# A change to a kernel

A Trainium2 kernel in raw Bass. Each change is traced through the code before it is run; then its result is given, and at the end why.

## The inputs

The reference program's inputs, by name, type and shape:

~~~text
x: float32 [2, 512, 128]
ctx_1024: float32 [2, 77, 128]
L0_xattn_W_q: float32 [128, 1024]
L0_xattn_W_kv: float32 [128, 2048]
L0_xattn_W_out: float32 [1024, 128]
L0_xattn_ln_gamma: float32 [128]
L0_xattn_ln_beta: float32 [128]
L0_ffn_Wg: float32 [128, 8]
L0_ffn_bg: float32 [8]
L0_ffn_W1: float32 [8, 128, 512]
L0_ffn_b1: float32 [8, 512]
L0_ffn_W3: float32 [8, 128, 512]
L0_ffn_b3: float32 [8, 512]
L0_ffn_W2: float32 [8, 512, 128]
L0_ffn_b2: float32 [8, 128]
~~~

## The kernel

This version passes the check below. Parts that the changes do not touch are left out, as marked.

~~~python
from contextlib import ExitStack
import concourse.bass as bass
from concourse import mybir
F32 = mybir.dt.float32
F32R = mybir.dt.float32r
F16 = mybir.dt.float16
I32 = mybir.dt.int32
U32 = mybir.dt.uint32
ALU = mybir.AluOpType
ACT = mybir.ActivationFunctionType
AX = mybir.AxisListType
P = 128
BANK = 512
EPS = 1e-5
HALF_ROOT = -0.5
E_BASE = 2.718281828459045
ROUND_128 = 1.5 * 2.0 ** 30
def build(nc, x, ctx_in, w_q, w_kv, w_out, gamma, beta, w_g, b_g, w_1, b_1, w_3, b_3, w_2, b_2, out):
    B, S, D = x.shape
    M = ctx_in.shape[1]
    INNER = w_q.shape[1]
    DH = 64
    H = INNER // DH
    PAIRS = H // 2
    E = w_1.shape[0]
    FF = w_1.shape[2]
    FC = FF // P
    T = B * S // P
    TB = S // P
    HM = H * M
    CH = -(-HM // P)
    N = B * S
    SCALE = DH ** -0.5
    assert D == P and TB * P == BANK and E == 8
    ctx = ExitStack()
    with ctx:
        def sb(name, shape, dt=F32):
            return ctx.enter_context(nc.sbuf_tensor(name, shape, dt))
        def sem(name):
            return ctx.enter_context(nc.semaphore(name))
        psum = ctx.enter_context(nc.psum_tensor("psum", [P, 8, BANK], F32))
        NT = (2 * N - E) // P + E
        K = 2
        PAD_ROW = N
        ROWS = 2 * N + P
        groups = [range(0, TB), range(TB, TB + 2), range(TB + 2, T - 1), range(T - 1, T)]
        ident = sb("ident", [P, P])
        neg_half = sb("neg_half", [P, T])
        euler = sb("euler", [P, T, E])
        x_sb = sb("x_sb", [P, T, P])
        ctx_sb = sb("ctx_sb", [M, B, P])
        wg_sb = sb("wg_sb", [P, E])
        bg_sb = sb("bg_sb", [P, E])
        early = sb("early", [P, 4 * INNER + PAIRS * P + 4 * PAIRS * B * M])
        taken = [0]
        def early_part(n):
            taken[0] += n
            return early[:, taken[0] - n:taken[0]]
# ... lines 59 to 63 left out
        vT = early_part(PAIRS * B * M).rearrange("p (a m) -> p a m", a=PAIRS)
        voT = early_part(B * HM).rearrange("p (b n) -> p b n", b=B)
        b13 = early[:, 0:2 * E * FF].rearrange("p (a e f) -> p a e f", a=2, e=E)
        b2 = early[:, 2 * E * FF:2 * E * FF + E * P].rearrange("p (e d) -> p e d", e=E)
        VECS = 2
        vec_rows = sb("vec_rows", [VECS, P])
        vecs = sb("vecs", [P, VECS])
        gamma_sb = vecs[:, VECS - 2:VECS - 1]
        beta_sb = vecs[:, VECS - 1:VECS]
        ctxT = sb("ctxT", [P, B * M])
        g_hi = sb("g_hi", [P, B, HM], F32R)
        g_lo = sb("g_lo", [P, B, HM], F32R)
        vo = sb("vo", [P, B, CH, P])
        stats = sb("stats", [P, T, 6])
        mv = sb("mv", [P, T, 2])
        rstd = sb("rstd", [P, T])
        xn = sb("xn", [P, T, P])
        xnT = sb("xnT", [P, T, P])
        xn_hi = sb("xn_hi", [P, T, P], F32R)
        xn_lo = sb("xn_lo", [P, T, P], F32R)
        NP_ = 4
        prob = sb("prob", [P, NP_, HM])
        probT = sb("probT", [P, 2, CH, P])
        negmax = sb("negmax", [P, T, H])
        rowsum = sb("rowsum", [P, T, H])
        x2 = sb("x2", [P, T, P])
        xf = sb("xf", [P, T, P])
        xfT = sb("xfT", [P, TB * P])
        iota_e = sb("iota_e", [P, E])
# ... lines 93 to 103 left out
        top_v = sb("top_v", [P, T, E])
# ... lines 105 to 112 left out
        perm = sb("perm", [P, T, K, P], F16)
# ... lines 114 to 125 left out
        eid = sb("eid", [1, NT], I32)
        shifted = sb("shifted", [P, T, E])
        expo = sb("expo", [P, T, E])
        zsum = sb("zsum", [P, T])
        den = sb("den", [P, T])
        gate_w = sb("gate_w", [P, T, K])
        w13 = sb("w13", [P, E, 2, FF])
        w2 = sb("w2", [P, E, FC, P])
        y_back = sb("y_back", [P, K, T, P])
        xf_dram = nc.dram_tensor("xf_scratch", [ROWS, P], F32, kind="Internal")
        y_dram = nc.dram_tensor("y_scratch", [ROWS + NT * P, P], F32, kind="Internal")
        GR = 4
        prob_room = prob[:, :, :].rearrange("p n c -> p (n c)")
        pre = prob_room[:, 0:3 * 2 * FF].rearrange("p (n a f) -> p n a f", n=3, a=2)
        silu = prob_room[:, 3 * 2 * FF:4 * 2 * FF].rearrange("p (n f) -> p n f", n=2)
        probT_room = probT[:, :, :, :].rearrange("p n c d -> p (n c d)")
        h = probT_room[:, 0:2 * FF].rearrange("p (n f) -> p n f", n=2)
        hT = probT_room[:, 2 * FF:4 * FF].rearrange("p (n c d) -> p n c d", n=2, c=FC)
        xt = probT_room[:, 4 * FF:4 * FF + 2 * P].rearrange("p (n d) -> p n d", n=2)
        xg = xnT[:, 0:GR, :]
        y_sb = xnT[:, GR:2 * GR, :]
        ld = {n: sem("ld_" + n) for n in ("x0", "x1", "ctx", "wq", "wk", "wv", "wout", "router", "vecs", "experts", "bias")}
        ident_ok = sem("ident_ok")
        ident_z = sem("ident_z")
        const_ok = sem("const_ok")
        pre_mm = sem("pre_mm")
        pre_act = sem("pre_act")
        pre_dve = sem("pre_dve")
        ln_stat = sem("ln_stat")
        ln_mv = sem("ln_mv")
# ... lines 156 to 168 left out
        G = len(groups)
# ... lines 170 to 175 left out
        rk_read = sem("rk_read")
        perm_ok = sem("perm_ok")
        hit_ok = sem("hit_ok")
        idx_mm = sem("idx_mm")
        idx_ok = sem("idx_ok")
        eid_ok = sem("eid_ok")
        row_ok = sem("row_ok")
        r_dve = sem("r_dve")
        zero_ok = sem("zero_ok")
        ones_ok = sem("ones_ok")
        xf_st = sem("xf_st")
        xg_ok = [sem(f"xg_ok{n}") for n in range(GR)]
        y_st = [sem(f"y_st{n}") for n in range(GR)]
        xt_mm = sem("xt_mm")
        xt_ok = sem("xt_ok")
        up_mm = sem("up_mm")
        pre_ok = sem("pre_ok")
        silu_ok = sem("silu_ok")
        h_ok = sem("h_ok")
        ht_mm = sem("ht_mm")
        ht_ok = sem("ht_ok")
        y_mm = sem("y_mm")
        y_ok = sem("y_ok")
        shift_ok = sem("shift_ok")
        expo_ok = sem("expo_ok")
        back = [sem(f"back{n}") for n in range(B)]
        half_sum = sem("half_sum")
        o_ok = sem("o_ok")
        stored = sem("stored")
        PER = BANK // (B * M)
        kv_groups = [range(i, min(i + PER, PAIRS)) for i in range(0, PAIRS, PER)]
        h_groups = [(par, g) for g in kv_groups for par in range(2)]
        def head_cols(a, par, g):
            return a[:, :, (par * PAIRS + g.start) * M:(par * PAIRS + g.stop) * M]
        def bank_heads(bank, g):
            return bank[:, 0:len(g) * B * M].rearrange("p (b n) -> p b n", b=B)
# ... lines 212 to 216 left out
        PB = 8
        def empties(n, who):
            return sum(who in emptied_by[k] for k, _ in plan[:n + 1])
        place = {key: n for n, key in enumerate(plan)}
        EARLY_VO = 2
        LEAD = 4
        LAG_T = 3
# ... lines 224 to 235 left out
        OWN = {("voT", 4): 3, ("voT", 5): 4}
        bank_of, before, rotation = {}, {}, [7, 6]
# ... lines 238 to 242 left out
        XFT_BANK = [0, 2, 0, 2]
        LG_BANK = [1, 3, 1, 3]
        RANK_BANK, IDX_BANK = 4, 5
        def y_bank(t):
            return psum[:, IDX_BANK, 0:P] if t == T - 2 else stage_bank(("y", t))[:, 0:P]
        OUT_PARTS = [slice(0, 2), slice(2, 4), slice(4, 6), slice(6, 8)]
        assert T == 8
        def stage_bank(key):
            return psum[:, bank_of[key], :]
        def rows(c):
            return min(P, HM - c * P)
        block = ctx.enter_context(nc.Block())
        @block.sync
        def _(sp):
            x_v = x.rearrange("b (t p) d -> p (b t) d", p=P)
            sp.dma_start(x_sb[:, 0:TB, :], x_v[:, 0:TB, :]).then_inc(ld["x0"], 16)
            sp.dma_start(wkv_sb[:, 0:INNER], w_kv[:, 0:INNER]).then_inc(ld["wk"], 16)
            row = 0
            for src in (gamma.rearrange("(o p) -> o p", o=1), beta.rearrange("(o p) -> o p", o=1)):
                sp.dma_start(vec_rows[row:row + src.shape[0], :], src).then_inc(ld["vecs"], 16)
                row += src.shape[0]
            sp.dma_start(wkv_sb[:, INNER:2 * INNER], w_kv[:, INNER:2 * INNER]).then_inc(ld["wv"], 16)
            sp.dma_start(wout_sb, w_out.rearrange("(c p) d -> p c d", p=P)).then_inc(ld["wout"], 16)
            sp.dma_start(wg_sb[:, :], w_g[:, :]).then_inc(ld["router"], 16)
            sp.dma_start(bg_sb[:, :], b_g.partition_broadcast(P)).then_inc(ld["router"], 16)
            for e in range(E):
                sp.dma_start(w13[:, e, 0, :], w_1[e:e + 1, :, :].rearrange("a k n -> (a k) n")).then_inc(ld["experts"], 16)
                sp.dma_start(w13[:, e, 1, :], w_3[e:e + 1, :, :].rearrange("a k n -> (a k) n")).then_inc(ld["experts"], 16)
                sp.dma_start(w2[:, e, :, :], w_2[e:e + 1, :, :].rearrange("a (c k) n -> k (a c) n", k=P)).then_inc(ld["experts"], 16)
            sp.wait_ge(zero_ok, 1)
            sp.dma_start(xf_dram[PAD_ROW:PAD_ROW + P, :], zero_rows[:, :]).then_inc(xf_st, 16)
            sp.wait_ge(st_free, slot[("vo", len(vo_groups) - 1)] + 1)
            for a, src in enumerate((b_1, b_3)):
                sp.dma_start(early[:, a * E * FF:(a + 1) * E * FF],
                             src.rearrange("e f -> (e f)").partition_broadcast(P)).then_inc(ld["bias"], 16)
            sp.dma_start(early[:, 2 * E * FF:2 * E * FF + E * P],
                         b_2.rearrange("e d -> (e d)").partition_broadcast(P)).then_inc(ld["bias"], 16)
            for n, g in enumerate(groups):
                sp.wait_ge(ln_out, 2 * T + g.stop)
                for k in range(K):
                    row = k * (N + P) + g.start * P
                    sp.dma_start(xf_dram[row:row + len(g) * P, :].rearrange("(t p) d -> p t d", p=P),
                                 xf[:, g.start:g.stop, :]).then_inc(xf_st, 16)
            for s in range(GR):
                sp.wait_ge(y_st[s], 16 * len(range(s, NT, GR)))
            for b in range(B):
                for k in range(K):
                    row = k * (N + P) + b * BANK
                    sp.dma_start(y_back[:, k, b * TB:(b + 1) * TB, :],
                                 y_dram[row:row + BANK, :].rearrange("(t p) d -> p t d", p=P)).then_inc(back[b], 16)
            out_v = out.rearrange("b (t p) d -> p (b t) d", p=P)
            for n, tiles in enumerate(OUT_PARTS):
                sp.wait_ge(o_ok, tiles.stop)
                sp.dma_start(out_v[:, tiles, :], xn[:, tiles, :]).then_inc(stored, 16)
            sp.wait_ge(stored, 16 * len(OUT_PARTS))
        @block.gpsimd
        def _(pool):
            pool.memset(ident[:, :], 0.0).then_inc(ident_z, 1)
            pool.wait_ge(ident_z, 1)
            pool.affine_select(out=ident[:, :], in_=ident[:, :], compare_op=ALU.not_equal, fill=1.0,
                               base=0, pattern=[[-1, P]], channel_multiplier=1).then_inc(ident_ok, 1)
            pool.memset(neg_half[:, :], HALF_ROOT).then_inc(const_ok, 1)
            pool.memset(lower[:, :, :], 1.0).then_inc(const_ok, 1)
            pool.memset(before_me[:, :], 1.0).then_inc(const_ok, 1)
            pool.memset(count_init[:, :], 0.0).then_inc(const_ok, 1)
            pool.memset(zero_rows[:, :], 0.0).then_inc(zero_ok, 1)
            def other_constants():
                pool.wait_ge(const_ok, 4)
                pool.affine_select(out=lower[:, :, :], in_=lower[:, :, :], compare_op=ALU.is_gt, fill=0.0,
                                   base=0, pattern=[[1, E], [-1, E]], channel_multiplier=0).then_inc(const_ok, 1)
                pool.affine_select(out=before_me[:, :], in_=before_me[:, :], compare_op=ALU.is_gt, fill=0.0,
                                   base=0, pattern=[[1, P]], channel_multiplier=-1).then_inc(const_ok, 1)
                pool.memset(count_init[0:1, T * E:(T + 1) * E], 63.5).then_inc(const_ok, 1)
                pool.memset(ones[:, :], 1.0).then_inc(const_ok, 1)
                pool.memset(euler[:, :, :], E_BASE).then_inc(const_ok, 1)
                pool.iota(iota_e[:, :], pattern=[[1, E]], base=0, channel_multiplier=0,
                          allow_small_or_imprecise_dtypes=True).then_inc(const_ok, 1)
                pool.iota(iota_j[:, :], pattern=[[P, NT]], base=0, channel_multiplier=0,
                          allow_small_or_imprecise_dtypes=True).then_inc(const_ok, 1)
                pool.iota(iota_pad[:, :], pattern=[[P, NT]], base=ROWS - PAD_ROW, channel_multiplier=0,
                          allow_small_or_imprecise_dtypes=True).then_inc(const_ok, 1)
                pool.iota(iota_q[:, :], pattern=[[1, P]], base=0, channel_multiplier=0,
                          allow_small_or_imprecise_dtypes=True).then_inc(const_ok, 1)
                pool.iota(row_base[:, :], pattern=[[0, 1]], base=PAD_ROW, channel_multiplier=1,
                          allow_small_or_imprecise_dtypes=True).then_inc(const_ok, 1)
                pool.iota(row_of[:, :, :], pattern=[[P, T], [N + P, K]], base=-PAD_ROW, channel_multiplier=1,
                          allow_small_or_imprecise_dtypes=True).then_inc(const_ok, 1)
            def rstd_step(n):
                tiles = slice(norms[n].start, norms[n].stop)
                pool.wait_ge(ln_mv, normed_by[n])
                pool.tensor_scalar(rstd[:, tiles], mv[:, tiles, 1], EPS, None, ALU.add).then_inc(ln_pool, 1)
                pool.wait_ge(ln_pool, 2 * n + 1)
                pool.tensor_tensor(rstd[:, tiles], rstd[:, tiles], neg_half[:, tiles], ALU.pow).then_inc(ln_pool, 1)
            for n in range(4):
                rstd_step(n)
                if n == 0:
                    other_constants()
            def add_x(t):
                pool.wait_ge(st_free, slot[("y", t)] + 1)
                pool.tensor_tensor(x2[:, t, :], x_sb[:, t, :], xf[:, t, :], ALU.add).then_inc(x2_ok, 1)
            for t in range(T):
                if t >= LAG_T:
# ... lines 345 to 352 left out
                if t == 0:
                    second = slice(TB, T)
                    pool.wait_ge(st_free, slot[("xnT", 2)] + 1)
                    pool.tensor_scalar(xn_hi[:, second, :], xnT[:, second, :], 1.0, 1.0, ALU.mult, ALU.mult).then_inc(xn_split, 1)
                    pool.wait_ge(xn_split, 1)
                    pool.tensor_tensor(xn_lo[:, second, :], xnT[:, second, :], xn_hi[:, second, :].bitcast(F32),
                                       ALU.subtract).then_inc(xn_ok[2], 1)
            add_x(T - LAG_T)
            for n in range(5, 4 + G):
                rstd_step(n)
            def gather(j):
                if j == 0:
                    pool.wait_ge(idx_ok, 1)
                    pool.wait_ge(xf_st, 16 * (1 + K * G))
                elif j >= GR:
                    pool.wait_ge(xt_mm, j - GR + 1)
                pool.indirect_dma_start(xg[:, j % GR, :], None, xf_dram[:, :],
                                        bass.IndirectOffsetOnAxis(ap=idx[:, j:j + 1], axis=0)).then_inc(xg_ok[j % GR], 16)
            def scatter(j):
                pool.wait_ge(y_ok, j + 1)
                if j == 0:
                    pool.wait_ge(row_ok, 1)
                pool.indirect_dma_start(y_dram[:, :], bass.IndirectOffsetOnAxis(ap=out_row[:, j:j + 1], axis=0),
                                        y_sb[:, j % GR, :], None).then_inc(y_st[j % GR], 16)
            for j in range(GR):
                gather(j)
            pool.wait_ge(shift_ok, 1)
            pool.tensor_tensor(expo[:, :, :], euler[:, :, :], shifted[:, :, :], ALU.pow).then_inc(expo_ok, 1)
            for j in range(NT):
                scatter(j)
                if j + GR < NT:
                    gather(j + GR)
        @block.scalar
        def _(act):
            act.dma_start(ctx_sb[:, :, :], ctx_in.rearrange("b m d -> m b d")).then_inc(ld["ctx"], 16)
            act.dma_start(x_sb[:, TB:T, :], x.rearrange("b (t p) d -> p (b t) d", p=P)[:, TB:T, :]).then_inc(ld["x1"], 16)
            act.dma_start(wq_sb, w_q[:, :]).then_inc(ld["wq"], 16)
            def empty_xnT(n, bank):
                tiles = slice(xn_tiles[n].start, xn_tiles[n].stop)
                for dst in (xn_hi, xnT) if n < 2 else (xnT,):
                    ins = act.activation(dst[:, tiles, :], bank[:, 0:len(xn_tiles[n]) * P].rearrange("p (a d) -> p a d", d=P),
                                         ACT.Identity, scale=gamma_sb, bias=beta_sb)
                return ins
            for n, (kind, i) in enumerate(plan):
                bank = psum[:, n % PB, :]
                act.wait_ge(pre_mm, n + 1)
                if kind == "ctxT":
                    ins = act.activation(ctxT[:, :], bank[:, 0:B * M], ACT.Copy)
                elif kind == "vecs":
                    ins = act.activation(vecs[:, :], bank[:, 0:VECS], ACT.Copy)
                elif kind == "wqT":
                    ins = act.activation(wqT[:, 4 * i:4 * i + 4, :], bank.rearrange("p (a d) -> p a d", d=P), ACT.Copy)
                elif kind == "kT":
# ... lines 406 to 416 left out
            def empty_stage(key, dst, src):
                act.wait_ge(st_mm, slot[key] + 1)
                act.activation(dst, src, ACT.Copy).then_inc(st_free, 1)
            def empty_xfT(n):
                g = groups[n]
                act.wait_ge(xft_mm, n + 1)
                act.activation(xfT[:, 0:len(g) * P], psum[:, XFT_BANK[n], 0:len(g) * P], ACT.Copy).then_inc(xft_ok, 1)
            def exps(t):
                act.wait_ge(s_sub, t + 1)
                act.activation(prob[:, t % NP_, :], prob[:, t % NP_, :], ACT.Exp).then_inc(s_exp, 1)
# ... lines 427 to 435 left out
            def empty_chunks(key, g, dst):
                full = [c for c in g if rows(c) == P]
                src = stage_bank(key).rearrange("p (a d) -> p a d", d=P)
                ins = act.activation(dst[:, full[0]:full[-1] + 1, :], src[:, 0:len(full), :], ACT.Copy)
                if len(full) < len(g):
                    c = g[-1]
                    ins = act.activation(dst[0:rows(c), c, :], src[0:rows(c), len(full), :], ACT.Copy)
                ins.then_inc(st_free, 1)
            act.wait_ge(st_mm, slot[("xnT", 2)] + 1)
            empty_xnT(2, stage_bank(("xnT", 2))).then_inc(st_free, 1)
            for i, (b, g) in enumerate(vo_groups):
                act.wait_ge(st_mm, slot[("vo", i)] + 1)
# ... lines 448 to 450 left out
            for t in range(T):
                for i, g in enumerate(pt_groups):
                    act.wait_ge(st_mm, slot[("pT", t, i)] + 1)
                    if i == 0 and t >= 2:
                        act.wait_ge(st_mm, slot[("y", t - 2)] + 1)
                    empty_chunks(("pT", t, i), g, probT[:, t % 2])
                if t + LAG_T < T:
                    exps(t + LAG_T)
                if t < T - 2:
                    empty_stage(("y", t), xf[:, t, :], stage_bank(("y", t))[:, 0:P])
                if t == T - LAG_T:
                    empty_xfT(0)
                if t == T - LAG_T - 1:
                    act.preload_act_table(ACT.Silu)
            for n in range(1, G):
                empty_xfT(n)
            def expert_xT(j):
                act.wait_ge(xt_mm, j + 1)
                if j >= 2:
                    act.wait_ge(up_mm, j - 1)
                act.activation(xt[:, j % 2, :], psum[:, 6, 0:P], ACT.Copy).then_inc(xt_ok, 1)
            expert_xT(0)
            for j in range(NT + 1):
                if j + 1 < NT:
                    expert_xT(j + 1)
                if j < NT:
                    act.wait_ge(pre_ok, j + 1)
                    if j >= 2:
                        act.wait_ge(h_ok, j - 1)
                    act.activation(silu[:, j % 2, :], pre[:, j % 3, 0, :], ACT.Silu).then_inc(silu_ok, 1)
                if j >= 1:
                    act.wait_ge(ht_mm, j)
# ... lines 483 to 487 left out
        def _(dve):
            def copy_bank(n, kind, i):
                bank = psum[:, n % PB, :]
                dve.wait_ge(pre_mm, n + 1)
                par, g = h_groups[i]
                dve.wait_ge(pre_act, empties(n, "a"))
                dve.scalar_tensor_tensor(
                    out=head_cols(g_lo, par, g), in0=bank_heads(bank, g), scalar=SCALE,
                    in1=head_cols(g_hi, par, g).bitcast(F32), op0=ALU.mult, op1=ALU.subtract).then_inc(pre_dve, 1)
            stat = [0]
            def ln_stats(src, tiles):
                for t in tiles:
                    dve.bn_stats(stats[:, t, :], src[:, t, :]).then_inc(ln_stat, 1)
                    stat[0] += 1
                for k, t in enumerate(tiles):
                    dve.wait_ge(ln_stat, stat[0] - len(tiles) + k + 1)
                    dve.bn_aggr(mv[:, t, :], stats[:, t, :]).then_inc(ln_mv, 1)
            def ln_apply(n, src, dst):
                dve.wait_ge(ln_pool, 2 * n + 2)
                for t in norms[n]:
                    dve.tensor_scalar(dst[:, t, :], src[:, t, :], mv[:, t, 0:1], rstd[:, t:t + 1],
                                      ALU.subtract, ALU.mult).then_inc(ln_out, 1)
            dve.wait_ge(ld["x0"], 16)
            ln_stats(x_sb, halves[0])
# ... lines 512 to 518 left out
            for n, (kind, i) in enumerate(plan):
                if kind == "g":
                    copy_bank(n, kind, i)
                elif kind == "xnT":
# ... lines 523 to 527 left out
                    dve.tensor_tensor(xn_lo[:, tiles, :], xnT[:, tiles, :], xn_hi[:, tiles, :].bitcast(F32),
                                      ALU.subtract).then_inc(xn_ok[i], 1)
            def scores(t):
                return psum[:, 3 * (t % 2):3 * (t % 2) + 3, :].rearrange("p a n -> p (a n)")[:, 0:HM].rearrange("p (h m) -> p h m", h=H)
            def heads(t):
                return prob[:, t % NP_, :].rearrange("p (h m) -> p h m", h=H)
            chain = [0]
            def sums(t):
                dve.wait_ge(s_exp, t + 1)
                dve.tensor_reduce(rowsum[:, t, :], heads(t), AX.X, ALU.add).then_inc(s_dve, 1)
                chain[0] += 1
                dve.wait_ge(s_dve, chain[0])
                dve.reciprocal(rowsum[:, t, :], rowsum[:, t, :]).then_inc(s_rcp, 1)
            for t in range(T):
# ... lines 542 to 547 left out
                dve.tensor_tensor(heads(t), scores(t),
                                  negmax[:, t, :].rearrange("p (h o) -> p h o", o=1).broadcast_to([P, H, M]),
                                  ALU.add).then_inc(s_sub, 1)
                if t == 0:
                    ln_apply(3, xn, xn)
                for k in {T - 3: [0], T - 2: [1], T - 1: [2, 3]}.get(t, []):
                    dve.wait_ge(x2_ok, k + 1)
                    ln_stats(x2, [k])
                if t >= 1:
                    sums(t - 1)
            ln_apply(4, x2, xf)
            sums(T - 1)
            dve.wait_ge(const_ok, 15)
            dve.wait_ge(ld["router"], 32)
            route = [0]
            def link(ins):
                ins.then_inc(r_dve, 1)
                route[0] += 1
                dve.wait_ge(r_dve, route[0])
            def late_stats(t):
                dve.wait_ge(x2_ok, t + 1)
                ln_stats(x2, [t])
            def add_direct(t):
                dve.wait_ge(*((y6_mm, 1) if t == T - 2 else (st_mm, slot[("y", t)] + 1)))
                dve.tensor_tensor(x2[:, t, :], x_sb[:, t, :], y_bank(t), ALU.add).then_inc(x2_ok, 1)
                late_stats(t)
            def top_two(n):
                g = groups[n]
                dve.wait_ge(lg_mm, n + 1)
                link(dve.tensor_tensor(lg[:, g.start:g.stop, :],
                                       psum[:, LG_BANK[n], 0:len(g) * E].rearrange("p (t e) -> p t e", e=E),
                                       bg_sb[:, :].rearrange("p (o e) -> p o e", o=1).broadcast_to([P, len(g), E]), ALU.add))
                for t in g:
                    ins = dve.max(top_v[:, t, :], lg[:, t, :])
                link(ins)
                for t in g:
                    ins = dve.max_index(top_i[:, t, :], top_v[:, t, :], lg[:, t, :])
                link(ins)
                for t in g:
                    ins = dve.tensor_tensor(mask[:, t, :, :],
                                            iota_e[:, :].rearrange("p (o e) -> p o e", o=1).broadcast_to([P, K, E]),
                                            top_i[:, t, 0:K].rearrange("p (k o) -> p k o", o=1).broadcast_to([P, K, E]),
                                            ALU.is_equal)
                link(ins)
                dve.tensor_tensor(sel[:, g.start:g.stop, :], mask[:, g.start:g.stop, 0, :], mask[:, g.start:g.stop, 1, :],
                                  ALU.add).then_inc(sel_ok, 1)
            def ranks(n):
                g = groups[n]
                dve.wait_ge(rk_mm, n + 1)
                for t in g:
                    ins = dve.tensor_tensor(ranked[:, t, :, :], mask[:, t, :, :],
                                            psum[:, RANK_BANK, t * E:(t + 1) * E].rearrange("p (o e) -> p o e", o=1)
                                            .broadcast_to([P, K, E]), ALU.mult)
                ins.then_inc(rk_read, 1)
                dve.wait_ge(rk_read, n + 1)
                with nc.allow_low_precision(reason="counts are whole numbers below 2048"):
                    link(dve.tensor_reduce(rank_i[:, g.start:g.stop, :], ranked[:, g.start:g.stop, :, :], AX.X, ALU.add))
                link(dve.tensor_scalar(floor_i[:, g.start:g.stop, :], rank_i[:, g.start:g.stop, :], -P, None, ALU.bitwise_and))
            def one_hots(n):
                g = groups[n]
                link(dve.tensor_tensor(q_of[:, g.start:g.stop, :], rank_i[:, g.start:g.stop, :], floor_i[:, g.start:g.stop, :],
                                       ALU.subtract))
                link(dve.tensor_tensor(val[:, g.start:g.stop, :], row_of[:, g.start:g.stop, :], q_of[:, g.start:g.stop, :],
                                       ALU.subtract))
                for t in g:
                    for k in range(K):
                        dve.tensor_scalar(perm[:, t, k, :], iota_q[:, :], q_of[:, t, k:k + 1], val[:, t, k:k + 1],
                                          ALU.is_equal, ALU.mult).then_inc(perm_ok, 1)
            late_stats(4)
            top_two(0)
            late_stats(5)
            ln_apply(5, x2, xf)
            add_direct(6)
            ranks(0)
            one_hots(0)
            ln_apply(6, x2, xf)
            top_two(1)
            add_direct(7)
            ranks(1)
            one_hots(1)
            ln_apply(7, x2, xf)
            top_two(2)
            ranks(2)
            one_hots(2)
            top_two(3)
            ranks(3)
            totals = psum[:, RANK_BANK, T * E:(T + 1) * E]
            link(dve.tensor_scalar(padded[:, :], totals, ROUND_128, ROUND_128, ALU.add, ALU.subtract))
            link(dve.tensor_tensor(low_pad[:, :, :], lower[:, :, :],
                                   padded[:, :].rearrange("p (o e) -> p o e", o=1).broadcast_to([P, E, E]), ALU.mult))
            link(dve.tensor_reduce(base[:, :], low_pad[:, :, :], AX.X, ALU.add))
            link(dve.tensor_tensor(based[:, :, :, :].rearrange("p t k e -> p (t k) e"),
                                   mask[:, :, :, :].rearrange("p t k e -> p (t k) e"),
                                   base[:, :].rearrange("p (o e) -> p o e", o=1).broadcast_to([P, T * K, E]), ALU.mult))
            link(dve.tensor_reduce(start_of[:, :, :], based[:, :, :, :], AX.X, ALU.add))
            link(dve.tensor_tensor(start_of[:, :, :], start_of[:, :, :], floor_i[:, :, :], ALU.add))
            dve.tensor_tensor(tile_hit[:, :, :, :].rearrange("p t k j -> p (t k) j"),
                              iota_j[:, :].rearrange("p (o j) -> p o j", o=1).broadcast_to([P, T * K, NT]),
                              start_of[:, :, :].rearrange("p t (k o) -> p (t k) o", o=1).broadcast_to([P, T * K, NT]),
                              ALU.is_equal).then_inc(hit_ok, 1)
            one_hots(3)
            link(dve.tensor_tensor(end_e[:, :], base[0:1, :], padded[0:1, :], ALU.add))
            link(dve.tensor_tensor(ended[:, :, :], iota_j[0:1, :].rearrange("p (j o) -> p j o", o=1).broadcast_to([1, NT, E]),
                                   end_e[:, :].rearrange("p (o e) -> p o e", o=1).broadcast_to([1, NT, E]), ALU.is_ge))
            link(dve.tensor_reduce(eid_f[:, :], ended[:, :, :], AX.X, ALU.add))
            dve.tensor_scalar(eid[:, :], eid_f[:, :], float(E - 1), None, ALU.min).then_inc(eid_ok, 1)
            dve.wait_ge(idx_mm, 1)
            dve.tensor_scalar(idx[:, :], psum[:, IDX_BANK, 0:NT], row_base[:, 0:1], None, ALU.add).then_inc(idx_ok, 1)
            link(dve.scalar_tensor_tensor(out=unused[:, :], in0=psum[:, IDX_BANK, 0:NT], scalar=0.0, in1=iota_pad[:, :],
                                          op0=ALU.is_equal, op1=ALU.mult))
            dve.scalar_tensor_tensor(out=out_row[:, :], in0=psum[:, IDX_BANK, 0:NT], scalar=row_base[:, 0:1], in1=unused[:, :],
                                     op0=ALU.add, op1=ALU.add).then_inc(row_ok, 1)
            dve.tensor_tensor(shifted[:, :, :], top_v[:, :, :], top_v[:, :, 0:1].broadcast_to([P, T, E]),
                              ALU.subtract).then_inc(shift_ok, 1)
            dve.wait_ge(eid_ok, 1)
            dve.wait_ge(ld["bias"], 48)
            expert = {}
            def bias_up(j):
                expert[j] = dve.value_load(eid[0:1, j:j + 1], min_val=0, max_val=E - 1)
                dve.wait_ge(up_mm, j + 1)
                if j >= 3:
                    dve.wait_ge(h_ok, j - 2)
                    dve.wait_ge(silu_ok, j - 2)
                dve.tensor_tensor(pre[:, j % 3, :, :], psum[:, 2 * (j % 2):2 * (j % 2) + 2, :],
                                  b13[:, :, bass.ds(expert[j], 1), :].rearrange("p a e f -> p a (e f)"),
                                  ALU.add).then_inc(pre_ok, 1)
            def bias_down(j):
                dve.wait_ge(y_mm, j + 1)
                if j >= GR:
                    dve.wait_ge(y_st[j % GR], 16 * (j // GR))
                dve.tensor_tensor(y_sb[:, j % GR, :], psum[:, 7, 0:P],
                                  b2[:, bass.ds(expert[j], 1), :].rearrange("p e d -> p (e d)"), ALU.add).then_inc(y_ok, 1)
            def gates():
                dve.wait_ge(expo_ok, 1)
                link(dve.tensor_reduce(zsum[:, :], expo[:, :, :], AX.X, ALU.add))
                link(dve.tensor_tensor(den[:, :], expo[:, :, 0], expo[:, :, 1], ALU.add))
                link(dve.scalar_tensor_tensor(out=den[:, :], in0=zsum[:, :], scalar=1e-6, in1=den[:, :], op0=ALU.mult, op1=ALU.add))
                link(dve.reciprocal(den[:, :], den[:, :]))
                link(dve.tensor_tensor(gate_w[:, :, :], expo[:, :, 0:K],
                                       den[:, :].rearrange("p (t o) -> p t o", o=1).broadcast_to([P, T, K]), ALU.mult))
            for j in range(NT + 2):
                if j < NT:
# ... lines 690 to 709 left out
        def _(pe):
            def mm3(dst, w_h, w_l, m_h, m_l):
                pe.matmul(dst, w_h, m_h, start=True, stop=False)
                pe.matmul(dst, w_l, m_h, start=False, stop=False)
                return pe.matmul(dst, w_h, m_l, start=False, stop=True)
            def open_pre(n):
                if n >= PB:
                    for who, s in (("a", pre_act), ("d", pre_dve)):
                        if who in emptied_by[plan[n - PB][0]]:
                            pe.wait_ge(s, empties(n - PB, who))
                return psum[:, n % PB, :]
            def both_parities(banks, g, done, left, right):
                for k, pair in enumerate(g):
                    for par in range(2):
                        r = slice(DH * par, DH * par + DH)
                        ins = pe.matmul(bank_heads(banks[par], g)[:, :, k * M:(k + 1) * M], left[r, pair, :],
                                        right[r, pair, :].rearrange("p (b m) -> p b m", b=B),
                                        start=True, stop=True)
                        if k == len(g) - 1:
                            ins.then_inc(done, 1)
            def tokens_T(n, bank):
                pe.wait_ge(ln_out, 2 * TB * (n // 2 + 1))
                for k, t in enumerate(xn_tiles[n]):
                    ins = pe.transpose(bank[:, k * P:(k + 1) * P], xn[:, t, :], ident[:, :])
                return ins
            pe.wait_ge(ident_ok, 1)
            def warm_up(n):
                for k in range(n):
                    pe.transpose(psum[:, PB - 1, 0:P], ident[:, :], ident[:, :])
# ... lines 739 to 773 left out
            def score_mm(t):
                b = t // TB
                for n, tiles in enumerate(xn_tiles):
                    if t == tiles.start:
                        pe.wait_ge(xn_ok[n], 1)
                if t >= 2:
                    pe.wait_ge(s_sub, t - 1)
                for k in range(3):
                    cols = slice(k * BANK, min((k + 1) * BANK, HM))
                    ins = mm3(psum[:, 3 * (t % 2) + k, 0:cols.stop - cols.start], xn_hi[:, t, :], xn_lo[:, t, :],
                              g_hi[:, b, cols], g_lo[:, b, cols])
                ins.then_inc(s_mm, 1)
            def open_stage(key):
                if before[key] and not (key in OWN and before[key][0] == "voT"):
                    pe.wait_ge(st_free, slot[before[key]] + 1)
                elif key in OWN:
                    pe.wait_ge(s_sub, 2 if key[0] == "voT" else T if OWN[key] >= 3 else T - 1)
                return stage_bank(key)
            def value_T(i):
                bank = open_stage(("vT", i))
                for k, pair in enumerate(kv_groups[i]):
                    ins = pe.matmul(bank[:, k * B * M:(k + 1) * B * M],
                                    wkv_sb[:, INNER + pair * P:INNER + (pair + 1) * P], ctxT[:, :], start=True, stop=True)
                ins.then_inc(st_mm, 1)
            def value_out(i):
                pe.wait_ge(st_free, slot[("vT", i // 2)] + 1)
                both_parities([open_stage(("voT", i)), open_stage(("voT", i + 1))], h_groups[i][1], st_mm, wout_sb, vT)
            def emptied(n):
                pe.wait_ge(pre_act, empties(n, "a"))
                pe.wait_ge(pre_dve, empties(n, "d"))
# ... lines 804 to 815 left out
            for i in range(2, len(h_groups), 2):
                value_out(i)
            tokens_T(2, open_stage(("xnT", 2))).then_inc(st_mm, 1)
            def value_chunks(i):
                b, g = vo_groups[i]
                pe.wait_ge(st_free, slot[("voT", len(h_groups) - 1)] + 1)
                bank = open_stage(("vo", i))
                for k, c in enumerate(g):
                    ins = pe.transpose(bank[0:rows(c), k * P:(k + 1) * P], voT[:, b, c * P:c * P + rows(c)], ident[:, :])
                ins.then_inc(st_mm, 1)
            def tokens_xfT(n):
                g = groups[n]
                if n == 0:
                    pe.wait_ge(s_sub, T)
                elif n >= 2:
                    pe.wait_ge(xft_ok, n - 1)
                pe.wait_ge(ln_out, 2 * T + g.stop)
                for k, t in enumerate(g):
                    ins = pe.transpose(psum[:, XFT_BANK[n], k * P:(k + 1) * P], xf[:, t, :], ident[:, :])
                ins.then_inc(xft_mm, 1)
            def logits(n):
                g = groups[n]
                pe.wait_ge(xft_ok, n + 1)
                if n >= 2:
                    pe.wait_ge(sel_ok, n - 1)
                for k, t in enumerate(g):
                    ins = pe.matmul(psum[:, LG_BANK[n], k * E:(k + 1) * E], xfT[:, k * P:(k + 1) * P], wg_sb[:, :],
                                    start=True, stop=True)
                ins.then_inc(lg_mm, 1)
            def count_ranks(n):
                g = groups[n]
                pe.wait_ge(sel_ok, n + 1)
                if n == 0:
                    pe.wait_ge(const_ok, 15)
                    pe.matmul(psum[:, RANK_BANK, 0:(T + 1) * E], ones[:, :], count_init[:, :], start=True, stop=False,
                              skip_group_check=True)
                else:
                    pe.wait_ge(rk_read, n)
                for t in g:
                    pe.matmul(psum[:, RANK_BANK, (t + 1) * E:(T + 1) * E].rearrange("p (s e) -> p s e", e=E), ones[:, :],
                              sel[:, t:t + 1, :].broadcast_to([P, T - t, E]), start=False, stop=False, skip_group_check=True)
                    ins = pe.matmul(psum[:, RANK_BANK, t * E:(t + 1) * E], before_me[:, :], sel[:, t, :],
                                    start=False, stop=True, skip_group_check=True)
                ins.then_inc(rk_mm, 1)
            def slot_rows():
                pe.wait_ge(hit_ok, 1)
                for t in range(T):
                    if t == T - 1:
                        pe.wait_ge(perm_ok, T * K)
                    for k in range(K):
                        ins = pe.matmul(psum[:, IDX_BANK, 0:NT], perm[:, t, k, :], tile_hit[:, t, k, :],
                                        start=(t == 0 and k == 0), stop=(t == T - 1 and k == K - 1))
                ins.then_inc(idx_mm, 1)
            expert = {}
            def expert_xT(j):
                pe.wait_ge(xg_ok[j % GR], 16 * (j // GR + 1))
                if j >= 1:
                    pe.wait_ge(xt_ok, j)
                pe.transpose(psum[:, 6, 0:P], xg[:, j % GR, :], ident[:, :]).then_inc(xt_mm, 1)
            def up(j):
                expert[j] = pe.value_load(eid[0:1, j:j + 1], min_val=0, max_val=E - 1)
                pe.wait_ge(xt_ok, j + 1)
                if j >= 2:
                    pe.wait_ge(pre_ok, j - 1)
                for a in range(2):
                    ins = pe.matmul(psum[:, 2 * (j % 2) + a, :], xt[:, j % 2, :],
                                    w13[:, bass.ds(expert[j], 1), a, :].rearrange("p e f -> p (e f)"), start=True, stop=True)
                ins.then_inc(up_mm, 1)
            def gate_T(j):
                pe.wait_ge(h_ok, j + 1)
                if j >= 2:
                    pe.wait_ge(ht_ok, j - 1)
                for c in range(FC):
                    ins = pe.transpose(psum[:, 4 + j % 2, c * P:(c + 1) * P], h[:, j % 2, c * P:(c + 1) * P], ident[:, :])
                ins.then_inc(ht_mm, 1)
            def down(j):
                pe.wait_ge(ht_ok, j + 1)
                if j >= 1:
                    pe.wait_ge(y_ok, j)
                for c in range(FC):
                    ins = pe.matmul(psum[:, 7, 0:P], hT[:, j % 2, c, :],
                                    w2[:, bass.ds(expert[j], 1), c, :].rearrange("p e d -> p (e d)"),
                                    start=(c == 0), stop=(c == FC - 1))
                ins.then_inc(y_mm, 1)
# ... lines 900 to 905 left out
            for t in range(T):
# ... lines 907 to 909 left out
                        if t + LEAD < T:
                            score_mm(t + LEAD)
                    bank = open_stage(("pT", t, i))
                    for k, c in enumerate(g):
                        ins = pe.transpose(bank[0:rows(c), k * P:(k + 1) * P], prob[:, t % NP_, c * P:c * P + rows(c)], ident[:, :])
                    ins.then_inc(st_mm, 1)
                if t == T - 2:
                    logits(0)
                elif t == T - 1:
                    logits(1)
                    count_ranks(0)
                    tokens_xfT(2)
                bank = psum[:, IDX_BANK, :] if t == T - 2 else open_stage(("y", t))
                if t == 0:
                    pe.wait_ge(st_free, slot[("vo", len(vo_groups) - 1)] + 1)
                for c in range(CH):
                    if c % 4 == 0:
                        pe.wait_ge(st_free, slot[("pT", t, c // 4)] + 1)
                    ins = pe.matmul(bank[:, 0:P], probT[0:rows(c), t % 2, c, :], vo[0:rows(c), t // TB, c, :],
                                    start=(c == 0), stop=(c == CH - 1))
                ins.then_inc(y6_mm if t == T - 2 else st_mm, 1)
                if t == T - LAG_T:
                    tokens_xfT(0)
                elif t == T - 2:
                    tokens_xfT(1)
            count_ranks(1)
            logits(2)
            tokens_xfT(3)
            count_ranks(2)
            logits(3)
            count_ranks(3)
            slot_rows()
            pe.wait_ge(ld["experts"], 16 * 3 * E)
            pe.wait_ge(eid_ok, 1)
# ... lines 944 to 953 left out
_INS = ['x', 'ctx_1024', 'L0_xattn_W_q', 'L0_xattn_W_kv', 'L0_xattn_W_out', 'L0_xattn_ln_gamma', 'L0_xattn_ln_beta',
        'L0_ffn_Wg', 'L0_ffn_bg', 'L0_ffn_W1', 'L0_ffn_b1', 'L0_ffn_W3', 'L0_ffn_b3', 'L0_ffn_W2', 'L0_ffn_b2']
_OUTS = [((2, 512, 128), 'float32')]
def kernel(**inputs):
# ... lines 958 to 963 left out
    for name in _INS:
        a = _np.ascontiguousarray(inputs[name])
        arrays[f"in_{name}_dram"] = a
        args.append(nc.dram_tensor(f"in_{name}_dram", a.shape, _mybir.dt.from_np(a.dtype), kind="ExternalInput").ap())
    for i, (shape, dtype) in enumerate(_OUTS):
        dt = _mybir.dt.from_np(_np.dtype(dtype))
        args.append(nc.dram_tensor(f"out_{i}_dram", shape, dt, kind="ExternalOutput").ap())
# ... lines 971 to 975 left out
~~~

## The check

Each version is built for the chip and then run in the instruction-level simulator with its race detector on. The run must end, and the outputs must be finite and agree with the reference within bounds. A version can fail by a data race, a semaphore race, a deadlock, NaN or inf, wrong values, a read of memory that it has not written, or a refusal by the build. The simulator fills memory that was never written with NaN and refuses most reads of bytes that still belong to an earlier tile.

## Change 1, to the kernel above

~~~diff
--- before.py
+++ after.py
@@ -13,7 +13,6 @@
 BANK = 512
 EPS = 1e-5
 HALF_ROOT = -0.5
-E_BASE = 2.718281828459045
 ROUND_128 = 1.5 * 2.0 ** 30
 def build(nc, x, ctx_in, w_q, w_kv, w_out, gamma, beta, w_g, b_g, w_1, b_1, w_3, b_3, w_2, b_2, out):
     B, S, D = x.shape
@@ -46,7 +45,6 @@
         groups = [range(0, TB), range(TB, TB + 2), range(TB + 2, T - 1), range(T - 1, T)]
         ident = sb("ident", [P, P])
         neg_half = sb("neg_half", [P, T])
-        euler = sb("euler", [P, T, E])
         x_sb = sb("x_sb", [P, T, P])
         ctx_sb = sb("ctx_sb", [M, B, P])
         wg_sb = sb("wg_sb", [P, E])
@@ -71,8 +69,9 @@
         gamma_sb = vecs[:, VECS - 2:VECS - 1]
         beta_sb = vecs[:, VECS - 1:VECS]
         ctxT = sb("ctxT", [P, B * M])
-        g_hi = sb("g_hi", [P, B, HM], F32R)
-        g_lo = sb("g_lo", [P, B, HM], F32R)
+        g_room = sb("g_room", [P, 2 * B * HM])
+        g_hi = g_room[:, 0:B * HM].rearrange("p (b n) -> p b n", b=B).bitcast(F32R)
+        g_lo = g_room[:, B * HM:2 * B * HM].rearrange("p (b n) -> p b n", b=B).bitcast(F32R)
         vo = sb("vo", [P, B, CH, P])
         stats = sb("stats", [P, T, 6])
         mv = sb("mv", [P, T, 2])
@@ -134,7 +133,8 @@
         y_back = sb("y_back", [P, K, T, P])
         xf_dram = nc.dram_tensor("xf_scratch", [ROWS, P], F32, kind="Internal")
         y_dram = nc.dram_tensor("y_scratch", [ROWS + NT * P, P], F32, kind="Internal")
-        GR = 4
+        GR = 16
+        YR = 6
         prob_room = prob[:, :, :].rearrange("p n c -> p (n c)")
         pre = prob_room[:, 0:3 * 2 * FF].rearrange("p (n a f) -> p n a f", n=3, a=2)
         silu = prob_room[:, 3 * 2 * FF:4 * 2 * FF].rearrange("p (n f) -> p n f", n=2)
@@ -142,8 +142,8 @@
         h = probT_room[:, 0:2 * FF].rearrange("p (n f) -> p n f", n=2)
         hT = probT_room[:, 2 * FF:4 * FF].rearrange("p (n c d) -> p n c d", n=2, c=FC)
         xt = probT_room[:, 4 * FF:4 * FF + 2 * P].rearrange("p (n d) -> p n d", n=2)
-        xg = xnT[:, 0:GR, :]
-        y_sb = xnT[:, GR:2 * GR, :]
+        xg = g_room[:, 0:GR * P].rearrange("p (n d) -> p n d", n=GR)
+        y_sb = xnT[:, 0:YR, :]
         ld = {n: sem("ld_" + n) for n in ("x0", "x1", "ctx", "wq", "wk", "wv", "wout", "router", "vecs", "experts", "bias")}
         ident_ok = sem("ident_ok")
         ident_z = sem("ident_z")
@@ -185,7 +185,7 @@
         ones_ok = sem("ones_ok")
         xf_st = sem("xf_st")
         xg_ok = [sem(f"xg_ok{n}") for n in range(GR)]
-        y_st = [sem(f"y_st{n}") for n in range(GR)]
+        y_st = [sem(f"y_st{n}") for n in range(YR)]
         xt_mm = sem("xt_mm")
         xt_ok = sem("xt_ok")
         up_mm = sem("up_mm")
@@ -283,8 +283,8 @@
                     row = k * (N + P) + g.start * P
                     sp.dma_start(xf_dram[row:row + len(g) * P, :].rearrange("(t p) d -> p t d", p=P),
                                  xf[:, g.start:g.stop, :]).then_inc(xf_st, 16)
-            for s in range(GR):
-                sp.wait_ge(y_st[s], 16 * len(range(s, NT, GR)))
+            for s in range(YR):
+                sp.wait_ge(y_st[s], 16 * len(range(s, NT, YR)))
             for b in range(B):
                 for k in range(K):
                     row = k * (N + P) + b * BANK
@@ -314,7 +314,6 @@
                                    base=0, pattern=[[1, P]], channel_multiplier=-1).then_inc(const_ok, 1)
                 pool.memset(count_init[0:1, T * E:(T + 1) * E], 63.5).then_inc(const_ok, 1)
                 pool.memset(ones[:, :], 1.0).then_inc(const_ok, 1)
-                pool.memset(euler[:, :, :], E_BASE).then_inc(const_ok, 1)
                 pool.iota(iota_e[:, :], pattern=[[1, E]], base=0, channel_multiplier=0,
                           allow_small_or_imprecise_dtypes=True).then_inc(const_ok, 1)
                 pool.iota(iota_j[:, :], pattern=[[P, NT]], base=0, channel_multiplier=0,
@@ -373,15 +372,14 @@
                 if j == 0:
                     pool.wait_ge(row_ok, 1)
                 pool.indirect_dma_start(y_dram[:, :], bass.IndirectOffsetOnAxis(ap=out_row[:, j:j + 1], axis=0),
-                                        y_sb[:, j % GR, :], None).then_inc(y_st[j % GR], 16)
-            for j in range(GR):
+                                        y_sb[:, j % YR, :], None).then_inc(y_st[j % YR], 16)
+            AHEAD = 8
+            for j in range(AHEAD):
                 gather(j)
-            pool.wait_ge(shift_ok, 1)
-            pool.tensor_tensor(expo[:, :, :], euler[:, :, :], shifted[:, :, :], ALU.pow).then_inc(expo_ok, 1)
             for j in range(NT):
+                if j + AHEAD < NT:
+                    gather(j + AHEAD)
                 scatter(j)
-                if j + GR < NT:
-                    gather(j + GR)
         @block.scalar
         def _(act):
             act.dma_start(ctx_sb[:, :, :], ctx_in.rearrange("b m d -> m b d")).then_inc(ld["ctx"], 16)
@@ -460,10 +458,11 @@
                     empty_stage(("y", t), xf[:, t, :], stage_bank(("y", t))[:, 0:P])
                 if t == T - LAG_T:
                     empty_xfT(0)
-                if t == T - LAG_T - 1:
-                    act.preload_act_table(ACT.Silu)
             for n in range(1, G):
                 empty_xfT(n)
+            act.wait_ge(shift_ok, 1)
+            act.activation(expo[:, :, :], shifted[:, :, :], ACT.Exp).then_inc(expo_ok, 1)
+            act.preload_act_table(ACT.Silu)
             def expert_xT(j):
                 act.wait_ge(xt_mm, j + 1)
                 if j >= 2:
@@ -557,7 +556,7 @@
                     sums(t - 1)
             ln_apply(4, x2, xf)
             sums(T - 1)
-            dve.wait_ge(const_ok, 15)
+            dve.wait_ge(const_ok, 14)
             dve.wait_ge(ld["router"], 32)
             route = [0]
             def link(ins):
@@ -616,19 +615,18 @@
             late_stats(4)
             top_two(0)
             late_stats(5)
+            add_direct(6)
             ln_apply(5, x2, xf)
-            add_direct(6)
             ranks(0)
+            ln_apply(6, x2, xf)
             one_hots(0)
-            ln_apply(6, x2, xf)
+            add_direct(7)
             top_two(1)
-            add_direct(7)
             ranks(1)
+            ln_apply(7, x2, xf)
             one_hots(1)
-            ln_apply(7, x2, xf)
             top_two(2)
             ranks(2)
-            one_hots(2)
             top_two(3)
             ranks(3)
             totals = psum[:, RANK_BANK, T * E:(T + 1) * E]
@@ -645,6 +643,9 @@
                               iota_j[:, :].rearrange("p (o j) -> p o j", o=1).broadcast_to([P, T * K, NT]),
                               start_of[:, :, :].rearrange("p t (k o) -> p (t k) o", o=1).broadcast_to([P, T * K, NT]),
                               ALU.is_equal).then_inc(hit_ok, 1)
+            dve.tensor_tensor(shifted[:, :, :], top_v[:, :, :], top_v[:, :, 0:1].broadcast_to([P, T, E]),
+                              ALU.subtract).then_inc(shift_ok, 1)
+            one_hots(2)
             one_hots(3)
             link(dve.tensor_tensor(end_e[:, :], base[0:1, :], padded[0:1, :], ALU.add))
             link(dve.tensor_tensor(ended[:, :, :], iota_j[0:1, :].rearrange("p (j o) -> p j o", o=1).broadcast_to([1, NT, E]),
@@ -657,8 +658,6 @@
                                           op0=ALU.is_equal, op1=ALU.mult))
             dve.scalar_tensor_tensor(out=out_row[:, :], in0=psum[:, IDX_BANK, 0:NT], scalar=row_base[:, 0:1], in1=unused[:, :],
                                      op0=ALU.add, op1=ALU.add).then_inc(row_ok, 1)
-            dve.tensor_tensor(shifted[:, :, :], top_v[:, :, :], top_v[:, :, 0:1].broadcast_to([P, T, E]),
-                              ALU.subtract).then_inc(shift_ok, 1)
             dve.wait_ge(eid_ok, 1)
             dve.wait_ge(ld["bias"], 48)
             expert = {}
@@ -673,9 +672,9 @@
                                   ALU.add).then_inc(pre_ok, 1)
             def bias_down(j):
                 dve.wait_ge(y_mm, j + 1)
-                if j >= GR:
-                    dve.wait_ge(y_st[j % GR], 16 * (j // GR))
-                dve.tensor_tensor(y_sb[:, j % GR, :], psum[:, 7, 0:P],
+                if j >= YR:
+                    dve.wait_ge(y_st[j % YR], 16 * (j // YR))
+                dve.tensor_tensor(y_sb[:, j % YR, :], psum[:, 7, 0:P],
                                   b2[:, bass.ds(expert[j], 1), :].rearrange("p e d -> p (e d)"), ALU.add).then_inc(y_ok, 1)
             def gates():
                 dve.wait_ge(expo_ok, 1)
@@ -846,7 +845,7 @@
                 g = groups[n]
                 pe.wait_ge(sel_ok, n + 1)
                 if n == 0:
-                    pe.wait_ge(const_ok, 15)
+                    pe.wait_ge(const_ok, 14)
                     pe.matmul(psum[:, RANK_BANK, 0:(T + 1) * E], ones[:, :], count_init[:, :], start=True, stop=False,
                               skip_group_check=True)
                 else:
@@ -916,9 +915,8 @@
                 if t == T - 2:
                     logits(0)
                 elif t == T - 1:
-                    logits(1)
+                    tokens_xfT(1)
                     count_ranks(0)
-                    tokens_xfT(2)
                 bank = psum[:, IDX_BANK, :] if t == T - 2 else open_stage(("y", t))
                 if t == 0:
                     pe.wait_ge(st_free, slot[("vo", len(vo_groups) - 1)] + 1)
@@ -930,8 +928,8 @@
                 ins.then_inc(y6_mm if t == T - 2 else st_mm, 1)
                 if t == T - LAG_T:
                     tokens_xfT(0)
-                elif t == T - 2:
-                    tokens_xfT(1)
+            logits(1)
+            tokens_xfT(2)
             count_ranks(1)
             logits(2)
             tokens_xfT(3)
~~~

### Trace

1. The hunks in order.
- `E_BASE`, `euler` and its memset are removed; both waits on `const_ok` go from 15 to 14.
- `g_hi` and `g_lo` become `.bitcast(F32R)` views of a new F32 tensor `g_room`.
- `GR` goes from 4 to 16, `YR = 6` is new; `xg` moves into `g_room[:, 0:2048]`, `y_sb` becomes `xnT[:, 0:6, :]`; 16 `xg_ok` and 6 `y_st` semaphores.
- The SP final waits, `scatter` and `bias_down` count by `YR`.
- Pool: 8 gathers ahead, `gather(j + 8)` before `scatter(j)`; the Pool `pow` and its `shift_ok` wait go.
- ACT: waits `shift_ok`, computes `expo` by `Exp`, then preloads Silu.
- DVE: the late order is rearranged; `shifted` moves up behind `tile_hit`; `one_hots(2)` moves behind it.
- PE: at t = 7 `tokens_xfT(1)`, `count_ranks(0)`; after the loop `logits(1)`, `tokens_xfT(2)`.

2. Constants. Increments of `const_ok`: 4 memsets, then in `other_constants` 2 selects, 3 memsets and 6 iotas, total 15 before. Without `euler` it is 14, equal to the new waits. Closed.

3. Shapes. T = 8, TB = 4, N = 1024, NT = 2040 // 128 + 8 = 23. `groups` are [0..3], [4,5], [6], [7]. Scores use three banks, so HM lies above 1024; `g_room` holds 4·HM > 4096 elements, and 2048 fits. Space is unchanged except that `euler` goes. Semaphores grow by 14, small against the 256 on the core, of which some are reserved, given in the Trainium skill's page "Trainium Kernel Development and Optimization".

4. Reuse of `g_room` by gathers. Is any score matmul still reading `g_hi` when `gather(0)` lands? `gather(0)` waits `idx_ok`; the DVE `idx` write waits `idx_mm`, raised by the last matmul of `slot_rows`, issued after every `score_mm`. The page "PSUM — Partial Sum Buffer" states that matmuls start and complete in program order. Gathers 1 to 15 issue after that wait on the same Pool queue. The writers of `g_hi` and `g_lo` come before the scores. Ordered. The F32R view is written by engine instructions and read by matmuls as before; the gather writes the plain F32 view from F32 DRAM, so no cast arises.

5. Gather ring. j = 0..15 fill slots 0..15 once. j = 16 takes slot 0 and waits `xt_mm >= 1`; j = 22 takes slot 6 and waits `xt_mm >= 7`. PE waits `xg_ok[j % 16] >= 16 * (j // 16 + 1)`. Could gather 16 fill a wait meant for gather 0? It issues only after transpose 0 finished, which had passed that wait. Deadlock? `gather(16)` is issued at j = 8 after `scatter(7)`, which waited `y_ok >= 8`, so `xt_mm` is far above 1. PE's `expert_xT(j + small)` finds its gather issued 8 ahead. No cycle.

6. Scatter ring. `bias_down(6)` writes slot 0 after `y_st[0] >= 16`; `bias_down(22)` writes slot 4 after `y_st[4] >= 48` (scatters 4, 10, 16). SP waits 64 for s = 0..4 and 48 for s = 5: range(5, 23, 6) = 5, 11, 17. Matches. The next scatter on a slot waits `y_ok`, behind the DVE wait. `xnT` tiles 0..5 were last read by the hi/lo splits, long before through the score chain. The rest of the DVE expert loop is left out.

7. `expo` on ACT. DVE writes `shifted` from `top_v`, whose `max` writes were linked in `top_two`. ACT waits `shift_ok >= 1`; `gates` waits `expo_ok`. Does ACT block something DVE needs first? Before the wait ACT has run `empty_xfT(3)`; DVE needs `lg_mm`, `rk_mm` up to 4, all independent of later ACT work. `expert_xT(0)` comes after. No cycle. The argument is at most 0 and the table error is small.

8. DVE order against `ln_pool` and `ln_mv`. Stats order stays 4, 5, 6, 7 in tile order. `ln_apply(5)` waits `ln_pool >= 12`, which needs `ln_mv` through tile 5 on Pool, raised already. `add_direct(6)` now precedes it and waits `y6_mm`: PE at t = 6 runs `logits(0)`, needing `xft_ok >= 1`, then the y6 matmuls needing ACT's pT copies; nothing from DVE later than `ln_apply(4)`. `x2_ok`: `late_stats(5)` waits 6 before the direct add raises 7; `late_stats(6)` waits 7; tile 7 gives 8. Same counts.

9. PE t = 7. `tokens_xfT(1)` waits `ln_out >= 16 + 6`: `ln_apply(4)` gives 4 and `ln_apply(5)` gives 2, available after y6. It writes bank 2, a score bank of even tiles; `tokens_xfT(0)` already waited `s_sub >= 8`. `count_ranks(0)` waits `sel_ok >= 1`. DVE `ranks(0)` then passes. y7 needs ACT's pT(7) copies, which come before `empty_xfT(1)` on ACT. DVE `add_direct(7)` passes on `st_mm`. `ln_apply(6)` does not depend on PE.

10. After the loop. `logits(1)` waits `xft_ok >= 2`; ACT `empty_xfT(1)` waits `xft_mm >= 2`, met. `tokens_xfT(2)` waits `xft_ok >= 1` (bank 0 emptied) and `ln_out >= 23`, from `ln_apply(6)`. `count_ranks(1)` waits `sel_ok >= 2`, `rk_read >= 1`; `top_two(1)` needs `lg_mm >= 2`, met. `tokens_xfT(3)` waits `ln_out >= 24` from `ln_apply(7)`, which follows `ranks(1)`, which needs `count_ranks(1)`, issued earlier on PE. No cycle.

11. The single buffer `xfT`. Does `empty_xfT(n)` overwrite it while `logits(n - 1)` reads? It waits `xft_mm >= n + 1`, raised by transposes of `tokens_xfT(n)`. PE order is now logits(0), xfT(1), logits(1), xfT(2), logits(2), xfT(3), logits(3): each transpose follows the previous logits matmuls, which complete first. Protected.

12. Banks 4 and 5. `count_ranks(0)` writes bank 4 and DVE reads bank 5 (y6): different banks. Bank 4 as a score bank is freed by `s_sub >= 8`. `slot_rows` writes bank 5 after `hit_ok`, long after `add_direct(6)`, whose `x2_ok` DVE waited on.

13. `perm` in `slot_rows`. The loop: `pe.wait_ge(hit_ok, 1)`, then `if t == T - 1: pe.wait_ge(perm_ok, T * K)`. For t = 0..6 the matmuls read `perm[:, t, k, :]` behind `hit_ok` alone. Tiles 0..5 are written by `one_hots(0)` and `one_hots(1)`, ahead of many linked DVE instructions and the `tile_hit` write. Tile 6 is group 2. Who writes `perm[:, 6]`? `one_hots(2)`, now issued after `.then_inc(hit_ok, 1)` and after `shifted`. It runs two linked subtracts, then the two `tensor_scalar` writes raising `perm_ok` to 13 and 14. PE, released by `hit_ok`, runs 12 small matmuls for t = 0..5 and at t = 6 reads `perm[:, 6, 0, :]` with no wait. The only `perm_ok` wait comes at t = 7, after those reads. Nothing orders the DVE write of `perm[:, 6]` with the PE read. These bytes have no earlier writer, so an early read sees unwritten memory; a late one is still an unordered pair.

14. Weighing. Steps 2 to 12 close, with the build's treatment of the bitcast view as a small open risk. Step 13 is a fault on every schedule: write and read of `perm[:, 6, :, :]` lack any semaphore edge. If PE arrives first the simulator could report it as a read of unwritten memory, or NaN in `idx`; the missing order itself is what the race detector is expected to flag. The forecast is a data race in `slot_rows` at t = 6.

Verdict before the run: it fails with a data race (chance of passing: 4 in 100).

### Result

The version read memory that it had not written, or went out of bounds.

~~~text
RuntimeError: Attempt to read data for sbuf tensor perm (id: 53) accessed memory that's uninitialized
~~~

## Trying a fix

Step 13 found this fault. The message names `perm`, here `perm[:, 6]`, read before `one_hots(2)` wrote it; id 53 is only the tensor's number. The repair must make the t = 6 matmuls wait for `perm_ok` 14, which keeps the new DVE order and the early `hit_ok`.

~~~diff
--- before.py
+++ after.py
@@ -860,6 +860,6 @@
                 pe.wait_ge(hit_ok, 1)
                 for t in range(T):
-                    if t == T - 1:
-                        pe.wait_ge(perm_ok, T * K)
+                    if t >= T - 2:
+                        pe.wait_ge(perm_ok, (t + 1) * K)
                     for k in range(K):
                         ins = pe.matmul(psum[:, IDX_BANK, 0:NT], perm[:, t, k, :], tile_hit[:, t, k, :],
~~~

Tiles 0 to 5 give 12 increments of `perm_ok`, `one_hots(2)` raises 13 and 14, and `one_hots(3)` raises 15 and 16. The waits for 14 and 16 cover both late tiles. The uncounted increments follow linked DVE steps, so 14 is not ambiguous. DVE needs nothing from `slot_rows` before `idx_mm`, so no cycle arises. The remaining risk lies in the expert loop, not reached before and partly left out. Chance of passing: 87 in 100.

The patched version passed the check.

The run confirms that the wait at t = 6 removes the failure and that the rest of change 1, the expert loop included, passes the check; the patched version was not run on a chip. The patch cures the fault. It gives up only the start of tile 6's matmuls ahead of `one_hots(2)`; the early `hit_ok` and the new DVE order stay. Tile 6 is the only tile of `perm` that the new DVE order left uncovered.

## Why change 1 failed

The rule comes from the Trainium skill's page "Trainium Architecture — The Big Picture": engines run in parallel and are ordered only by semaphores. In the passing kernel `one_hots(2)` stood before linked DVE instructions and `hit_ok`, so that wait covered tile 6. A chip is exposed too (not run): stale `perm` would feed `idx` and `out_row`, the row indices of the indirect DMAs.

The trace in hindsight. Step 13 found the fault, and its counts hold. Step 14 chose the wrong class: "the missing order itself is what the race detector is expected to flag". It named the early read as a possible report, but did not weigh which access comes first. Step 13 already held the deciding fact: "These bytes have no earlier writer, so an early read sees unwritten memory".

The printed code pointed to the early read. After `hit_ok`, PE has no wait before t = 6 and only matmuls of `0:NT`, 23 columns. DVE must run `shifted`, then two `link(...)` instructions, each with a semaphore wait, before `perm[:, t, k, :]` is written. With the read first, as the message shows, no write yet exists to pair it with, and the read itself is refused.

Step 9 is wrong to say that "`ln_apply(6)` does not depend on PE". It normalises tile 6, which `add_direct(6)` builds from the PE's y6 product, and on DVE it follows `ranks(0)`, which waits for `rk_mm`. The y6 matmuls and `count_ranks(0)` are issued on PE before `tokens_xfT(2)` waits for `ln_apply(6)`, so this makes no cycle.

The counts of steps 2, 3, 5 and 6 recount correctly. The patched version passed, so the check found no second fault behind this one.

To carry over. When a producer is moved behind the increment that its consumer waits on, check every index the consumer reads under that wait alone. If the unordered write is the first write of those bytes, the reader has the shorter path and the simulator refuses such a read, as it does for these matmuls, expect a read of unwritten memory rather than a reported race.
